# A change to a kernel

A Trainium2 kernel in raw Bass. Each change is traced through the code before it is run; then its result is given, and at the end why.

## The inputs

From the reference program:

~~~python
kernel_name = 'mk_audio_tower_d1_tok_audfeat768_r4_c3646a'
~~~

The reference program's inputs, by name, type and shape:

~~~text
x: float32 [128, 256, 8]
L0_tok_W: float32 [192, 128]
L0_tok_b: float32 [192]
L0_attn_W_attn: float32 [192, 576]
L0_attn_b_attn: float32 [576]
L0_attn_W_proj: float32 [192, 192]
L0_attn_b_proj: float32 [192]
L0_ffn_enc_w: float32 [192, 64]
L0_ffn_enc_b: float32 [64]
L0_ffn_sw_w: float32 [64, 8]
L0_ffn_sw_b: float32 [8]
L0_ffn_w1: float32 [8, 192, 64]
L0_ffn_b1: float32 [8, 64]
L0_ffn_w2: float32 [8, 64, 192]
L0_ffn_b2: float32 [8, 192]
~~~

## The kernel

This version passes the check below.

~~~python
from contextlib import ExitStack
import concourse.bass as bass
from concourse import mybir
F32 = mybir.dt.float32
F16 = mybir.dt.float16
BF16 = mybir.dt.bfloat16
ALU = mybir.AluOpType
ACT = mybir.ActivationFunctionType
AX_X = mybir.AxisListType.X
ds = bass.ds
P = 128
B, T_IN, C_IN = 128, 256, 8
STRIDE = 8
CH = STRIDE * C_IN
T = T_IN // STRIDE - 1
TP = 32
D = 192
H, HD = 12, 16
HA, HB = 8, 4
NB = P // TP
NG = B // NB
NPAIR = NG // 2
NBLK = NG // 4
E, R = 8, 64
ER = E * R
WS = 64.0
EPS = 1e-5
MASKED = -1e30
OFF = 32768.0 * WS
PW = 2 * P
BW = 4 * P
FIRST = D + 7
LATER = 1168
def audio_tower(nc, x, tok_w, first_rows, qkv_w, proj_w, later_rows, w1, w2, out):
    x_rows = x.rearrange("b (c t) f -> (b c) (t f)", t=STRIDE).rearrange("(g p) f -> p g f", p=P)
    with ExitStack() as ctx:
        def sb(name, shape, dt=F32):
            return ctx.enter_context(nc.sbuf_tensor(name, shape, dt))
        def sem(name):
            return ctx.enter_context(nc.semaphore(name))
        tok_w_f = sb("tok_w_f", [P, 2, D])
        qkv_w_f = sb("qkv_w_f", [P, 3, 3 * D])
        proj_w_f = sb("proj_w_f", [P, 3, D])
        w1_f = sb("w1_f", [P, 3, ER])
        w2_f = sb("w2_f", [P, 4, D])
        first_f = sb("first_f", [P, FIRST])
        tok_b = first_f[:, 0:D]
        qk_b_f = first_f[:, D:D + 3]
        b1_f = first_f[:, D + 3:D + 7]
        later_f = sb("later_f", [P, LATER])
        proj_b = later_f[:, 0:D]
        sw_b = later_f[:, D:D + E]
        v_b_wide = later_f[:, 200:456].rearrange("p (k c) -> p k c", k=2)
        enc_b_wide = later_f[0:R, 456:584]
        sw_w_f = later_f[0:R, 584:592]
        enc_wt_f = later_f[0:R, 592:976].rearrange("p (k c) -> p k c", k=3)
        b2_f = later_f[0:40, 976:1168]
        qk_b_s = sb("qk_b_s", [P, 3])
        tok_w_h = sb("tok_w_h", [P, 2, D], F16)
        tok_w_l = sb("tok_w_l", [P, 2, D], F16)
        qkv_h = sb("qkv_h", [P, 3, 3 * D], F16)
        qkv_l = sb("qkv_l", [P, 2, 3 * D], F16)
        proj_h = sb("proj_h", [P, 3, D], F16)
        proj_l = sb("proj_l", [P, 2, D], F16)
        w1_h = sb("w1_h", [P, 3, ER], F16)
        w1_l = sb("w1_l", [P, 2, ER], F16)
        w2_h = sb("w2_h", [P, 4, D], F16)
        w2_l = sb("w2_l", [P, 4, D], F16)
        router_f = sb("router_f", [P, 3, E])
        router_h = sb("router_h", [P, 3, E], F16)
        router_l = sb("router_l", [P, 2, E], F16)
        b2_h = sb("b2_h", [40, D], F16)
        b2_parts = sb("b2_parts", [40, D], F16)
        out_b = sb("out_b", [P, D])
        route_b = sb("route_b", [P, E])
        ident = sb("ident", [P, P], F16)
        causal = sb("causal", [P, H, TP], BF16)
        lower = sb("lower", [9, 4, P], BF16)
        pick = sb("pick", [P, E])
        x_f = sb("x_f", [P, NG, CH])
        x_s = sb("x_s", [P, NG, 2, CH], F16)
        xT = sb("xT", [P, PW + 1], F16)
        h_all = sb("h_all", [P, NPAIR, 2, D])
        stats = sb("stats", [P, 2, 2, 6])
        mv = sb("mv", [P, 2, 2, 2])
        var_eps = sb("var_eps", [P, 2, 2])
        half = sb("half", [P, 2])
        rstd = sb("rstd", [P, 2, 2])
        xn_f = sb("xn_f", [P, 2, D])
        xn_s = sb("xn_s", [P, 2, 2, D], F16)
        xnT = sb("xnT", [P, 3, PW], F16)
        qk_s = [sb(f"qk_s{u}", [P, 3, 2, PW], F16) for u in range(2)]
        v_s = [sb(f"v_s{u}", [P, 2, 2, H, HD + 1], F16) for u in range(2)]
        k_a = [sb(f"k_a{u}", [P, 2, HA, PW], F16) for u in range(2)]
        k_b = [sb(f"k_b{u}", [HB * HD, 2, HB, PW], F16) for u in range(2)]
        top = sb("top", [P, 2, H])
        scores = sb("scores", [P, 2, H, TP])
        prob = sb("prob", [P, 2, H, TP])
        probT = sb("probT", [P, 2, TP, H])
        probT_s = sb("probT_s", [P, 2, 2, TP, H], F16)
        p_mem = [sb(f"p_mem{u}", [P, 4 * P * H], F16) for u in range(2)]
        p_bd = [m[:].rearrange("p (g k c h) -> p g k c h", g=2, k=2, h=H) for m in p_mem]
        rden = sb("rden", [P, 2, H])
        y_f = sb("y_f", [P, 2, H, HD])
        y_s = sb("y_s", [P, 2, 2, D], F16)
        yT = sb("yT", [P, 3, PW], F16)
        h = sb("h", [P, 2, D])
        h2 = sb("h2", [P, 2, D])
        spacer = sb("spacer", [P, 1])
        x2_f = sb("x2_f", [P, 2, D])
        x2_s = sb("x2_s", [P, 2, 2, D], F16)
        x2T = sb("x2T", [P, 3, NG * P], F16)
        logit = sb("logit", [P, NG, E])
        l_top = sb("l_top", [P, NG])
        l_exp = sb("l_exp", [P, NG, E])
        l_sum = sb("l_sum", [P, NG])
        p_top = sb("p_top", [P, NG])
        cand = sb("cand", [P, NG, E])
        c_top = sb("c_top", [P, NG])
        onehot = x_s[:].rearrange("p g k c -> p g (k c)")
        ohT = [sb(f"ohT{u}", [64, BW], F16) for u in range(2)]
        g_f = [x_f[:].rearrange("p g c -> p (g c)")[:, u * BW:(u + 1) * BW] for u in range(2)]
        g_h = [m[:, 0:4 * BW].rearrange("p (j c) -> p j c", j=4) for m in p_mem]
        g_l = [m[:, 4 * BW:8 * BW].rearrange("p (j c) -> p j c", j=4) for m in p_mem]
        o_f = [m[:, 8 * BW:8 * BW + 8 * D].bitcast(F32).rearrange("p (g d) -> p g d", g=4) for m in p_mem]
        bank = [ctx.enter_context(nc.psum_tensor(f"bank{i}", [P, 512], F32)) for i in range(8)]
        t0 = bank[0][:].bitcast(F16).rearrange("p (k c) -> p k c", k=4)
        t1 = bank[1][:].bitcast(F16).rearrange("p (k c) -> p k c", k=4)
        hv = bank[2]
        yp = bank[3]
        qk01, qk2 = bank[4], bank[5]
        sc = [bank[6], bank[7]]
        pre = [bank[2], bank[3], bank[4], bank[5]]
        ffn = [bank[6], bank[7]]
        w_load = {n: sem(f"{n}_load") for n in ("tok", "first", "qkv", "later", "ffn")}
        x_load = [sem(f"x_load{i}") for i in range(4)]
        consts = sem("consts")
        zeroed = sem("zeroed")
        zeroed_d = sem("zeroed_d")
        zeroed_x = sem("zeroed_x")
        folded, folded_d = sem("folded"), sem("folded_d")
        split_a = sem("split_a")
        split_d = sem("split_d")
        x_hi = sem("x_hi")
        x_lo = sem("x_lo")
        xT_ps, xT_sb = sem("xT_ps"), sem("xT_sb")
        tok_ps, h_sb = sem("tok_ps"), sem("h_sb")
        bn1, ag1, rs1, xn_sb, xn_hi, xn_lo = (sem(n) for n in ("bn1", "ag1", "rs1", "xn_sb", "xn_hi", "xn_lo"))
        ve1, ve2 = sem("ve1"), sem("ve2")
        xnT_ps, xnT_sb = sem("xnT_ps"), sem("xnT_sb")
        qk_ps, qk_hi, qk_lo = sem("qk_ps"), sem("qk_hi"), sem("qk_lo")
        v_ps, v_hi, v_lo = sem("v_ps"), sem("v_hi"), sem("v_lo")
        k_bd = [sem(f"k_bd{u}") for u in range(2)]
        sc_ps, sc_top, sc_sb = sem("sc_ps"), sem("sc_top"), sem("sc_sb")
        pr_sb, pT_sb, pT_hi, pT_lo, pT_bd = (sem(n) for n in ("pr_sb", "pT_sb", "pT_hi", "pT_lo", "pT_bd"))
        pv_ps, rden_sb, y_sb, y_hi, y_lo = (sem(n) for n in ("pv_ps", "rden_sb", "y_sb", "y_hi", "y_lo"))
        yT_ps, yT_sb = sem("yT_ps"), sem("yT_sb")
        hb_sb, proj_ps, h2_sb, h2_kept = sem("hb_sb"), sem("proj_ps"), sem("h2_sb"), sem("h2_kept")
        bn2, ag2, rs2, x2_sb, x2_hi, x2_lo = (sem(n) for n in ("bn2", "ag2", "rs2", "x2_sb", "x2_hi", "x2_lo"))
        x2T_ps, x2T_sb = sem("x2T_ps"), sem("x2T_sb")
        logit_ps, router_d, router_a = sem("logit_ps"), sem("router_d"), sem("router_a")
        ohT_ps, ohT_sb = sem("ohT_ps"), sem("ohT_sb")
        pre_ps, g_sb, gh_sb, gl_sb = sem("pre_ps"), sem("g_sb"), sem("gh_sb"), sem("gl_sb")
        ffn_ps, o_sb, stored = sem("ffn_ps"), sem("o_sb"), sem("stored")
        X_CUTS = [0, 2, 8, 16, NG]
        def at_least(eng, s, n):
            if not isinstance(n, int) or n > 0:
                eng.wait_ge(s, n)
        def pipeline(eng, step, n, ahead, first, last):
            for t in range(first):
                step(t, t % 2, t // 2)
            with eng.Fori(first // 2, last // 2) as i:
                for u in range(2):
                    step(2 * i + u, u, i)
            for t in range(last, n + ahead):
                step(t, t % 2, t // 2)
        STAGES = 6
        def attention(eng, step):
            pipeline(eng, step, NPAIR, STAGES - 1, STAGES, NPAIR - 2)
        def has(t, lag):
            return not isinstance(t, int) or 0 <= t - lag < NPAIR
        block = ctx.enter_context(nc.Block())
        @block.sync
        def _(sp):
            sp.dma_start(x_f[:, 0:2, :], x_rows[:, 0:2, :]).then_inc(x_load[0], 16)
            sp.dma_start(tok_w_f[:], tok_w).then_inc(w_load["tok"], 16)
            sp.dma_start(first_f[:], first_rows).then_inc(w_load["first"], 16)
            sp.dma_start(x_f[:, 2:8, :], x_rows[:, 2:8, :]).then_inc(x_load[1], 16)
            sp.dma_start(qkv_w_f[:], qkv_w).then_inc(w_load["qkv"], 16)
            sp.dma_start(proj_w_f[:], proj_w).then_inc(w_load["later"], 16)
            sp.dma_start(later_f[:], later_rows).then_inc(w_load["later"], 16)
            for i in range(2, 4):
                a, b = X_CUTS[i], X_CUTS[i + 1]
                sp.dma_start(x_f[:, a:b, :], x_rows[:, a:b, :]).then_inc(x_load[i], 16)
            sp.dma_start(w1_f[:], w1).then_inc(w_load["ffn"], 16)
            sp.dma_start(w2_f[:], w2).then_inc(w_load["ffn"], 16)
            def step(t, u, i):
                if has(t, 3):
                    sp.wait_ge(pT_hi, t - 2)
                    sp.wait_ge(pT_lo, t - 2)
                    for b in range(NB):
                        r = slice(b * TP, (b + 1) * TP)
                        sp.dma_start(p_bd[1 - u][r, :, :, r, :], probT_s[r]).then_inc(pT_bd, 16)
                if has(t, 1):
                    sp.wait_ge(qk_hi, 2 * t)
                    sp.wait_ge(qk_lo, 2 * t)
                    for h in range(HA):
                        r = slice(h * HD, (h + 1) * HD)
                        sp.dma_start(k_a[1 - u][r, :, h, :], qk_s[1 - u][r, 1, :, :]).then_inc(k_bd[1 - u], 16)
                    for h in range(HB):
                        r = slice(h * HD, (h + 1) * HD)
                        s = slice(R + h * HD, R + (h + 1) * HD)
                        sp.dma_start(k_b[1 - u][r, :, h, :], qk_s[1 - u][s, 2, :, :]).then_inc(k_bd[1 - u], 16)
                if has(t, 4):
                    sp.wait_ge(h2_sb, t - 3)
                    sp.dma_start(h_all[:, t - 4], h2[:]).then_inc(h2_kept, 16)
            sp.wait_ge(zeroed, 2)
            sp.wait_ge(zeroed_d, 1)
            attention(sp, step)
            for s in range(NBLK):
                sp.wait_ge(o_sb, s + 1)
                at_least(sp, stored, 16 * NB * s)
                for b in range(NB):
                    dst = out.rearrange("(s g b) t d -> s b t g d", g=4, b=NB)[s, b]
                    sp.dma_start(dst, o_f[s % 2][b * TP:b * TP + T, :, :]).then_inc(stored, 16)
            sp.wait_ge(stored, 16 * NB * NBLK)
        @block.gpsimd
        def _(pool):
            made = [0]
            def make(ins):
                ins.then_inc(consts, 1)
                made[0] += 1
                pool.wait_ge(consts, made[0])
            make(pool.memset(half[:], -0.5))
            make(pool.memset(ident[:], 0.0))
            make(pool.affine_select(out=ident[:], in_=ident[:], compare_op=ALU.not_equal, fill=1.0, base=0,
                                    pattern=[[-1, P]], channel_multiplier=1))
            make(pool.memset(causal[:], 0.0))
            for b in range(NB):
                r = slice(b * TP, (b + 1) * TP)
                make(pool.affine_select(out=causal[r], in_=causal[r], compare_op=ALU.is_ge, fill=MASKED, base=0,
                                        pattern=[[0, H], [-1, TP]], channel_multiplier=1))
            make(pool.memset(lower[:], -OFF))
            make(pool.memset(lower[0:E], 0.0))
            lower_e = lower[0:E].rearrange("e j (k c) -> e j k c", k=2)
            make(pool.affine_select(out=lower_e, in_=lower_e, compare_op=ALU.not_equal, fill=OFF, base=0,
                                    pattern=[[-2, 4], [-1, 2], [0, R]], channel_multiplier=1))
            for u in range(2):
                pool.memset(p_mem[u][:].bitcast(F32), 0.0).then_inc(zeroed, 1)
            def step(t, u, i):
                if has(t, 3):
                    pool.wait_ge(pT_hi, t - 2)
                    pool.tensor_tensor(probT_s[:, :, 1], probT[:], probT_s[:, :, 0], ALU.subtract).then_inc(pT_lo, 1)
                if has(t, 4):
                    pool.wait_ge(y_hi, t - 3)
                    pool.tensor_tensor(y_s[:, :, 1, :], y_f[:].rearrange("p g h d -> p g (h d)"), y_s[:, :, 0, :],
                                       ALU.subtract).then_inc(y_lo, 1)
                if has(t, 0):
                    pool.wait_ge(ve1, t + 1)
                    pool.tensor_tensor(rstd[:, 0, :], var_eps[:, 0, :], half[:], ALU.pow).then_inc(rs1, 1)
                    if isinstance(t, int) and t == 0:
                        pool.wait_ge(folded, 3)
                    pool.tensor_tensor(h_all[:, t], h[:], out_b[:].unsqueeze(1).to_broadcast([P, 2, D]),
                                       ALU.add).then_inc(hb_sb, 1)
                    pool.wait_ge(xn_hi, t + 1)
                    pool.tensor_tensor(xn_s[:, :, 1, :], xn_f[:], xn_s[:, :, 0, :], ALU.subtract).then_inc(xn_lo, 1)
                if has(t, 4):
                    pool.wait_ge(ve2, t - 3)
                    pool.tensor_tensor(rstd[:, 1, :], var_eps[:, 1, :], half[:], ALU.pow).then_inc(rs2, 1)
                    pool.wait_ge(x2_hi, t - 3)
                    pool.tensor_tensor(x2_s[:, :, 1, :], x2_f[:], x2_s[:, :, 0, :], ALU.subtract).then_inc(x2_lo, 1)
            attention(pool, step)
        @block.scalar
        def _(act):
            def hi(dst, src):
                return act.activation(dst, src, ACT.Copy, scale=WS)
            def x_part(i):
                a, b = X_CUTS[i], X_CUTS[i + 1]
                act.wait_ge(x_load[i], 16)
                act.copy(x_s[:, a:b, 0, :], x_f[:, a:b, :]).then_inc(x_hi, 1)
            def setup(t):
                if t == 0:
                    x_part(0)
                    act.wait_ge(w_load["tok"], 16)
                    hi(tok_w_h[:], tok_w_f[:]).then_inc(split_a, 1)
                    x_part(1)
                    act.wait_ge(w_load["first"], 16)
                    hi(qk_b_s[:], qk_b_f).then_inc(split_a, 1)
                    act.wait_ge(w_load["qkv"], 16)
                    hi(qkv_h[:], qkv_w_f[:]).then_inc(split_a, 1)
                if t == 1:
                    act.wait_ge(w_load["later"], 32)
                    hi(proj_h[:], proj_w_f[:]).then_inc(split_a, 1)
                    x_part(2)
                    x_part(3)
                if t == 2:
                    hi(b2_h[0:E], b2_f[0:E])
                    hi(b2_h[32:32 + E], b2_f[32:32 + E]).then_inc(split_a, 1)
                    act.wait_ge(w_load["ffn"], 32)
                    hi(w1_h[:], w1_f[:]).then_inc(split_a, 1)
                if t == 3:
                    hi(w2_h[:], w2_f[:]).then_inc(split_a, 1)
                    act.wait_ge(folded, 3)
                    hi(router_h[:], router_f[:]).then_inc(split_a, 1)
            def x_turned(t):
                act.wait_ge(xT_ps, t + 1)
                at_least(act, tok_ps, t)
                act.copy(xT[:, 0:PW].rearrange("p (g c) -> p g c", g=2),
                         t0[:, 3:4, :].rearrange("p o (g c) -> p (o g) c", g=2)).then_inc(xT_sb, 1)
            def step(t, u, i):
                if isinstance(t, int):
                    setup(t)
                if isinstance(t, int) and t == 0:
                    x_turned(0)
                if has(t, 1):
                    act.wait_ge(xnT_ps, t)
                    at_least(act, v_ps, t - 1)
                    act.copy(xnT[:], t0[:, 0:3, :]).then_inc(xnT_sb, 1)
                if has(t, 2):
                    act.wait_ge(v_ps, t - 1)
                    at_least(act, pv_ps, t - 3)
                    act.copy(v_s[u][:, :, 0, :, 0:HD],
                             hv[:, 0:2 * D].rearrange("p (g h d) -> p g h d", g=2, h=H)).then_inc(v_hi, 1)
                if has(t, 3):
                    act.wait_ge(pT_sb, t - 2)
                    at_least(act, pT_bd, 16 * NB * (t - 3))
                    act.copy(probT_s[:, :, 0], probT[:]).then_inc(pT_hi, 1)
                if has(t, 4):
                    act.wait_ge(y_sb, t - 3)
                    at_least(act, yT_ps, t - 4)
                    act.copy(y_s[:, :, 0, :], y_f[:].rearrange("p g h d -> p g (h d)")).then_inc(y_hi, 1)
                if has(t, 1):
                    w = 1 - u
                    act.wait_ge(qk_ps, 2 * t - 1)
                    for j in range(2):
                        mm = act.activation(qk_s[w][:, j, 0, :], qk01[:, j * PW:(j + 1) * PW], ACT.Identity,
                                            bias=qk_b_s[:, j:j + 1])
                    mm.then_inc(qk_hi, 1)
                    act.wait_ge(qk_ps, 2 * t)
                    act.activation(qk_s[w][:, 2, 0, :], qk2[:, 0:PW], ACT.Identity, bias=qk_b_s[:, 2:3]).then_inc(qk_hi, 1)
                if has(t, -1):
                    x_turned(t + 1)
                if has(t, 5):
                    act.wait_ge(x2T_ps, t - 4)
                    act.copy(x2T[:, :, ds((t - 5) * PW, PW)], t1[:, 0:3, :]).then_inc(x2T_sb, 1)
                if has(t, 0):
                    act.wait_ge(xn_sb, t + 1)
                    at_least(act, xnT_ps, t)
                    act.copy(xn_s[:, :, 0, :], xn_f[:]).then_inc(xn_hi, 1)
                if has(t, 4):
                    act.wait_ge(yT_ps, t - 3)
                    at_least(act, proj_ps, t - 4)
                    act.copy(yT[:], t1[:, 0:3, :]).then_inc(yT_sb, 1)
                if has(t, 2):
                    act.wait_ge(sc_sb, t - 1)
                    at_least(act, pT_sb, t - 2)
                    act.activation(prob[:], scores[:], ACT.Exp, scale=0.25 / (WS * WS)).then_inc(pr_sb, 1)
                if has(t, 4):
                    act.wait_ge(x2_sb, t - 3)
                    at_least(act, x2T_ps, t - 4)
                    act.copy(x2_s[:, :, 0, :], x2_f[:]).then_inc(x2_hi, 1)
            attention(act, step)
            act.wait_ge(router_d, 3)
            act.activation(l_exp[:], l_exp[:], ACT.Exp).then_inc(router_a, 1)
            def ffn_step(s, u, i):
                if not isinstance(s, int) or s < NBLK:
                    act.wait_ge(ohT_ps, s + 1)
                    act.copy(ohT[u][:], t0[0:64, 0:2, :].rearrange("p k c -> p (k c)")).then_inc(ohT_sb, 1)
                    for j in range(4):
                        act.wait_ge(pre_ps, 4 * s + j + 1)
                        at_least(act, gl_sb, 4 * s + j - 1)
                        act.activation(g_f[j % 2], pre[j][:], ACT.Gelu, bias=b1_f[:, j:j + 1], scale=1.0 / WS).then_inc(g_sb, 1)
                        act.activation(g_h[u][:, j, :], pre[j][:], ACT.Gelu, bias=b1_f[:, j:j + 1],
                                       scale=1.0 / WS).then_inc(gh_sb, 1)
            pipeline(act, ffn_step, NBLK, 1, 4, NBLK)
        @block.vector
        def _(dve):
            def lo(dst, src, high):
                return dve.scalar_tensor_tensor(out=dst, in0=src, scalar=WS, in1=high, op0=ALU.mult, op1=ALU.subtract)
            def x_part(i):
                a, b = X_CUTS[i], X_CUTS[i + 1]
                dve.wait_ge(x_hi, i + 1)
                dve.tensor_tensor(x_s[:, a:b, 1, :], x_f[:, a:b, :], x_s[:, a:b, 0, :], ALU.subtract).then_inc(x_lo, 1)
            def setup(t):
                if t == 0:
                    dve.memset(xT[:, PW:PW + 1], 0.0).then_inc(zeroed_x, 1)
                    x_part(0)
                    dve.wait_ge(split_a, 1)
                    lo(tok_w_l[:], tok_w_f[:], tok_w_h[:]).then_inc(split_d, 1)
                    for u in range(2):
                        dve.memset(v_s[u][:, :, 0, :, HD:HD + 1], WS)
                        dve.memset(v_s[u][:, :, 1, :, HD:HD + 1], 0.0)
                    dve.memset(b2_parts[:], 0.0)
                    for u in range(2):
                        dve.memset(k_b[u][:].bitcast(F32), 0.0)
                        mm = dve.memset(k_a[u][:].bitcast(F32), 0.0)
                    mm.then_inc(zeroed_d, 1)
                if t == 1:
                    x_part(1)
                    dve.wait_ge(split_a, 3)
                    lo(qkv_l[:], qkv_w_f[:, 0:2, :], qkv_h[:, 0:2, :]).then_inc(split_d, 1)
                    dve.wait_ge(folded, 1)
                    dve.tensor_copy(router_f[:], sc[0][:, 0:3 * E].rearrange("p (k e) -> p k e", k=3)).then_inc(folded_d, 1)
                    dve.tensor_tensor(out_b[:], sc[1][:, 0:D], proj_b, ALU.add).then_inc(folded, 1)
                    dve.tensor_tensor(route_b[:], sc[1][:, D:D + E], sw_b, ALU.add).then_inc(folded, 1)
                if t == 2:
                    x_part(2)
                    x_part(3)
                    dve.wait_ge(split_a, 4)
                    lo(proj_l[:], proj_w_f[:, 0:2, :], proj_h[:, 0:2, :]).then_inc(split_d, 1)
                if t == 4:
                    dve.wait_ge(split_a, 8)
                    dve.wait_ge(zeroed_d, 1)
                    dve.tensor_copy(b2_parts[0:E], b2_h[0:E]).then_inc(split_d, 1)
                    lo(b2_parts[32:32 + E], b2_f[32:32 + E], b2_h[32:32 + E]).then_inc(split_d, 1)
                    lo(router_l[:], router_f[:, 0:2, :], router_h[:, 0:2, :]).then_inc(split_d, 1)
                    lo(w1_l[:], w1_f[:, 0:2, :], w1_h[:, 0:2, :]).then_inc(split_d, 1)
                if t == 5:
                    lo(w2_l[:], w2_f[:], w2_h[:]).then_inc(split_d, 1)
            def spread(p, k, rows, bn, ag, ve):
                for g in range(2):
                    dve.bn_stats(stats[:, k, g, :], rows[:, g, :]).then_inc(bn, 1)
                dve.wait_ge(bn, 2 * p + 2)
                dve.memset(spacer[:], 0.0)
                for g in range(2):
                    dve.bn_aggr(mv[:, k, g, :], stats[:, k, g, :]).then_inc(ag, 1)
                dve.wait_ge(ag, 2 * p + 2)
                dve.tensor_scalar(var_eps[:, k, :], mv[:, k, :, 1], EPS, None, ALU.add).then_inc(ve, 1)
            def centre(p, k, rows, dst, rs, done):
                dve.wait_ge(rs, p + 1)
                for g in range(2):
                    mm = dve.tensor_scalar(dst[:, g, :], rows[:, g, :], mv[:, k, g, 0:1], rstd[:, k, g:g + 1],
                                           ALU.subtract, ALU.mult)
                mm.then_inc(done, 1)
            def scores_top(p, g):
                s = sc[g][:, 0:H * TP].rearrange("p (h s) -> p h s", h=H)
                dve.wait_ge(sc_ps, 2 * p + g + 1)
                dve.tensor_reduce(top[:, g, :], s, AX_X, ALU.max).then_inc(sc_top, 1)
            def scores_less_top(p, g):
                s = sc[g][:, 0:H * TP].rearrange("p (h s) -> p h s", h=H)
                dve.wait_ge(sc_top, 2 * p + g + 1)
                if g == 0:
                    at_least(dve, pr_sb, p)
                mm = dve.tensor_tensor(scores[:, g], s, top[:, g, :].unsqueeze(2).to_broadcast([P, H, TP]),
                                       ALU.subtract)
                if g == 1:
                    mm.then_inc(sc_sb, 1)
            def step(t, u, i):
                if isinstance(t, int):
                    setup(t)
                if has(t, 3):
                    p = t - 3
                    dve.wait_ge(pr_sb, p + 1)
                    at_least(dve, pT_hi, p)
                    at_least(dve, pT_lo, p)
                    dve.transpose(probT[:].rearrange("p g t h -> p g h t"), prob[:]).then_inc(pT_sb, 1)
                if has(t, 2):
                    dve.wait_ge(v_hi, t - 1)
                    dve.tensor_tensor(v_s[u][:, :, 1, :, 0:HD], hv[:, 0:2 * D].rearrange("p (g h d) -> p g h d", g=2, h=H),
                                      v_s[u][:, :, 0, :, 0:HD], ALU.subtract).then_inc(v_lo, 1)
                if has(t, 4):
                    p = t - 4
                    dve.wait_ge(pv_ps, p + 1)
                    yv = yp[:, 0:2 * H * (HD + 1)].rearrange("p (g h d) -> p g h d", g=2, h=H)
                    dve.reciprocal(rden[:], yv[:, :, :, HD]).then_inc(rden_sb, 1)
                    dve.wait_ge(rden_sb, p + 1)
                    at_least(dve, y_hi, p)
                    at_least(dve, y_lo, p)
                    dve.tensor_tensor(y_f[:], yv[:, :, :, 0:HD], rden[:].unsqueeze(3).to_broadcast([P, 2, H, HD]),
                                      ALU.mult).then_inc(y_sb, 1)
                if has(t, 1):
                    w = 1 - u
                    for j in range(3):
                        if j != 1:
                            dve.wait_ge(qk_hi, 2 * t - 1 + j // 2)
                        src = qk01[:, j * PW:(j + 1) * PW] if j < 2 else qk2[:, 0:PW]
                        mm = dve.scalar_tensor_tensor(out=qk_s[w][:, j, 1, :], in0=src, scalar=qk_b_s[:, j:j + 1],
                                                      in1=qk_s[w][:, j, 0, :], op0=ALU.add, op1=ALU.subtract)
                        if j > 0:
                            mm.then_inc(qk_lo, 1)
                if has(t, 0):
                    dve.wait_ge(tok_ps, t + 1)
                    if isinstance(t, int) and t == 0:
                        dve.wait_ge(w_load["first"], 16)
                    at_least(dve, hb_sb, t)
                    dve.scalar_tensor_tensor(out=h[:], in0=hv[:, 0:2 * D].rearrange("p (g d) -> p g d", g=2),
                                             scalar=1.0 / WS, in1=tok_b.unsqueeze(1).to_broadcast([P, 2, D]),
                                             op0=ALU.mult, op1=ALU.add).then_inc(h_sb, 1)
                    dve.wait_ge(h_sb, t + 1)
                    spread(t, 0, h, bn1, ag1, ve1)
                if has(t, 2):
                    scores_top(t - 2, 0)
                if has(t, 0):
                    at_least(dve, xn_hi, t)
                    at_least(dve, xn_lo, t)
                    centre(t, 0, h, xn_f, rs1, xn_sb)
                if has(t, 2):
                    scores_less_top(t - 2, 0)
                    scores_top(t - 2, 1)
                    scores_less_top(t - 2, 1)
                if has(t, 4):
                    p = t - 4
                    dve.wait_ge(proj_ps, p + 1)
                    dve.wait_ge(hb_sb, p + 1)
                    at_least(dve, h2_kept, 16 * p)
                    dve.scalar_tensor_tensor(out=h2[:], in0=yp[:, 0:2 * D].rearrange("p (g d) -> p g d", g=2),
                                             scalar=1.0 / WS, in1=h_all[:, p], op0=ALU.mult, op1=ALU.add).then_inc(h2_sb, 1)
                    dve.wait_ge(h2_sb, p + 1)
                    spread(p, 1, h2, bn2, ag2, ve2)
                    at_least(dve, x2_hi, p)
                    at_least(dve, x2_lo, p)
                    centre(p, 1, h2, x2_f, rs2, x2_sb)
            attention(dve, step)
            dve.wait_ge(logit_ps, 1)
            dve.wait_ge(h2_kept, 16 * NPAIR)
            dve.scalar_tensor_tensor(out=logit[:], in0=hv[:, 0:NG * E].rearrange("p (g e) -> p g e", e=E), scalar=1.0 / WS,
                                     in1=route_b[:].unsqueeze(1).to_broadcast([P, NG, E]),
                                     op0=ALU.mult, op1=ALU.add).then_inc(router_d, 1)
            dve.wait_ge(router_d, 1)
            dve.tensor_reduce(l_top[:], logit[:], AX_X, ALU.max).then_inc(router_d, 1)
            dve.wait_ge(router_d, 2)
            l_top_w = l_top[:].unsqueeze(2).to_broadcast([P, NG, E])
            dve.tensor_tensor(l_exp[:], logit[:], l_top_w, ALU.subtract).then_inc(router_d, 1)
            dve.tensor_tensor(cand[:], logit[:], l_top_w, ALU.is_equal).then_inc(router_d, 1)
            dve.memset(onehot, 0.0).then_inc(router_d, 1)
            for e in range(E):
                dve.memset(pick[:, e:e + 1], float(E - e)).then_inc(router_d, 1)
            dve.wait_ge(router_d, 5 + E)
            dve.tensor_tensor(cand[:], cand[:], pick[:].unsqueeze(1).to_broadcast([P, NG, E]), ALU.mult).then_inc(router_d, 1)
            dve.wait_ge(router_d, 6 + E)
            dve.tensor_reduce(c_top[:], cand[:], AX_X, ALU.max).then_inc(router_d, 1)
            dve.wait_ge(router_d, 7 + E)
            for c in (0, 32):
                dve.tensor_tensor(onehot[:, :, c:c + E], cand[:], c_top[:].unsqueeze(2).to_broadcast([P, NG, E]),
                                  ALU.is_equal).then_inc(router_d, 1)
            dve.memset(onehot[:, :, E:E + 1], 1.0).then_inc(router_d, 1)
            dve.wait_ge(router_a, 1)
            dve.tensor_reduce(l_sum[:], l_exp[:], AX_X, ALU.add).then_inc(router_d, 1)
            dve.wait_ge(router_d, 11 + E)
            dve.reciprocal(l_top[:], l_sum[:]).then_inc(router_d, 1)
            dve.wait_ge(router_d, 12 + E)
            dve.tensor_scalar(p_top[:], l_top[:], 1.0 / WS, None, ALU.mult).then_inc(router_d, 1)
            dve.wait_ge(router_d, 13 + E)
            def ffn_step(s, u, i):
                if not isinstance(s, int) or s < NBLK:
                    for j in range(4):
                        dve.wait_ge(gh_sb, 4 * s + j + 1)
                        dve.tensor_tensor(g_l[u][:, j, :], g_f[j % 2], g_h[u][:, j, :], ALU.subtract).then_inc(gl_sb, 1)
                if not isinstance(s, int) or s >= 1:
                    q = s - 1
                    at_least(dve, stored, 16 * NB * (q - 1))
                    for g in range(4):
                        if g % 2 == 0:
                            dve.wait_ge(ffn_ps, 2 * q + g // 2 + 1)
                        mm = dve.scalar_tensor_tensor(out=o_f[1 - u][:, g, :], in0=ffn[g // 2][:, (g % 2) * D:(g % 2 + 1) * D],
                                                      scalar=p_top[:, ds(4 * q + g, 1)], in1=h_all[:, ds(2 * q + g // 2, 1), g % 2, :].rearrange("p o d -> p (o d)"),
                                                      op0=ALU.mult, op1=ALU.add)
                    mm.then_inc(o_sb, 1)
            pipeline(dve, ffn_step, NBLK, 1, 4, NBLK)
        @block.tensor
        def _(pe):
            def parts(w_h, w_l):
                return [(0, w_h[:, 0]), (1, w_h[:, 1]), (2, w_h[:, 2]), (0, w_l[:, 0]), (1, w_l[:, 1])]
            def rows_by_weights(dst, actT, c0, w_h, w_l, cols):
                five = parts(w_h, w_l)
                for n, (k, w) in enumerate(five):
                    mm = pe.matmul(dst, actT[:, k, c0:c0 + P], w[:, cols], start=(n == 0), stop=(n == 4))
                return mm
            def turn(bank_t, src, c0):
                for k in range(3):
                    mm = pe.transpose(bank_t[:, k, c0:c0 + P], src[:, k * P:(k + 1) * P], ident[:])
                return mm
            def fold():
                pe.wait_ge(w_load["later"], 32)
                for k in range(3):
                    pe.matmul(sc[0][:, k * E:(k + 1) * E], enc_wt_f[:, k, :], sw_w_f, start=(k == 0), stop=True,
                              skip_group_check=True)
                pe.matmul(sc[1][:, 0:D], v_b_wide[:, 0, :], proj_w_f[:, 0, :], start=True, stop=False, skip_group_check=True)
                pe.matmul(sc[1][:, 0:D], v_b_wide[0:R, 1, :], proj_w_f[0:R, 1, :], start=False, stop=True, skip_group_check=True)
                pe.matmul(sc[1][:, D:D + E], enc_b_wide, sw_w_f, start=False, stop=True,
                          skip_group_check=True).then_inc(folded, 1)
            def turn_x(t):
                if isinstance(t, int):
                    pe.wait_ge(x_lo, 1 if t < 1 else 2 if t < 4 else 4)
                at_least(pe, xnT_sb, t - 1)
                for g in range(2):
                    mm = pe.transpose(t0[:, 3, g * P:(g + 1) * P],
                                      x_s[:, ds(2 * t + g, 1)].rearrange("p o k c -> p (o k c)"), ident[:])
                mm.then_inc(xT_ps, 1)
            def scores_of(u, g):
                pe.matmul(sc[g][:, 0:H * TP], ident[:], causal[:].rearrange("p h s -> p (h s)"), start=True, stop=False,
                          skip_group_check=True)
                for rows, heads, j, k_of in ((slice(0, P), slice(0, HA * TP), 0, k_a), (slice(0, R), slice(HA * TP, H * TP), 2, k_b)):
                    for a, b in ((0, 0), (1, 0), (0, 1)):
                        for c in range(NB):
                            q = slice(g * P + c * TP, g * P + (c + 1) * TP)
                            mm = pe.matmul(sc[g][c * TP:(c + 1) * TP, heads], qk_s[u][rows, j, a, q], k_of[u][:, b, :, q],
                                           start=False, stop=(j == 2 and b == 1), skip_group_check=True)
                mm.then_inc(sc_ps, 1)
            def step(t, u, i):
                if isinstance(t, int) and t == 1:
                    fold()
                if isinstance(t, int) and t == 0:
                    pe.wait_ge(consts, 3)
                    turn_x(0)
                if has(t, 1):
                    pe.wait_ge(xn_hi, t)
                    pe.wait_ge(xn_lo, t)
                    pe.wait_ge(xT_sb, t + 1 if not isinstance(t, int) else min(t + 1, NPAIR))
                    for g in range(2):
                        mm = turn(t0, xn_s[:, g].rearrange("p k d -> p (k d)"), g * P)
                    mm.then_inc(xnT_ps, 1)
                    if isinstance(t, int) and t == 1:
                        pe.wait_ge(split_d, 2)
                    pe.wait_ge(xnT_sb, t)
                    at_least(pe, qk_lo, 2 * (t - 1))
                    for j in range(3):
                        dst = qk01[:, j * PW:(j + 1) * PW] if j < 2 else qk2[:, 0:PW]
                        for n, (k, w) in enumerate(parts(qkv_h, qkv_l)):
                            mm = pe.matmul(dst, w[:, j * P:(j + 1) * P], xnT[:, k, :], start=(n == 0), stop=(n == 4))
                        if j > 0:
                            mm.then_inc(qk_ps, 1)
                if has(t, 0):
                    if isinstance(t, int) and t == 0:
                        pe.wait_ge(split_d, 1)
                        pe.wait_ge(zeroed_x, 1)
                    pe.wait_ge(xT_sb, t + 1)
                    at_least(pe, v_lo, t - 1)
                    for g in range(2):
                        n = 0
                        for w in (tok_w_h, tok_w_l):
                            for half in range(2):
                                mm = pe.matmul(hv[:, g * D:(g + 1) * D], xT[:, g * P + half:g * P + half + P], w[:, half, :],
                                               start=(g == 0 and n == 0), stop=(n == 3), skip_group_check=True)
                                n += 1
                    mm.then_inc(tok_ps, 1)
                if has(t, -1):
                    turn_x(t + 1)
                if has(t, 5):
                    p = t - 5
                    pe.wait_ge(x2_hi, p + 1)
                    pe.wait_ge(x2_lo, p + 1)
                    for g in range(2):
                        mm = turn(t1, x2_s[:, g].rearrange("p k d -> p (k d)"), g * P)
                    mm.then_inc(x2T_ps, 1)
                if has(t, 2):
                    if isinstance(t, int) and t == 2:
                        pe.wait_ge(consts, 8)
                        pe.wait_ge(folded, 3)
                        pe.wait_ge(folded_d, 1)
                    pe.wait_ge(k_bd[u], 16 * (HA + HB) * i)
                    at_least(pe, sc_sb, t - 2)
                    scores_of(u, 0)
                if has(t, 4):
                    p = t - 4
                    pe.wait_ge(y_hi, p + 1)
                    pe.wait_ge(y_lo, p + 1)
                    at_least(pe, x2T_sb, p)
                    for g in range(2):
                        mm = turn(t1, y_s[:, g].rearrange("p k d -> p (k d)"), g * P)
                    mm.then_inc(yT_ps, 1)
                if has(t, 2):
                    scores_of(u, 1)
                if has(t, 4):
                    p = t - 4
                    if isinstance(t, int) and t == 4:
                        pe.wait_ge(split_d, 3)
                    pe.wait_ge(yT_sb, p + 1)
                    for g in range(2):
                        mm = rows_by_weights(yp[:, g * D:(g + 1) * D], yT, g * P, proj_h, proj_l, slice(0, D))
                    mm.then_inc(proj_ps, 1)
                if has(t, 1):
                    pe.wait_ge(h_sb, t + 1 if not isinstance(t, int) else min(t + 1, NPAIR))
                    for g in range(2):
                        mm = rows_by_weights(hv[:, g * D:(g + 1) * D], xnT, g * P, qkv_h, qkv_l, slice(2 * D, 3 * D))
                    mm.then_inc(v_ps, 1)
                if has(t, 3):
                    p = t - 3
                    pe.wait_ge(pT_bd, 16 * NB * (p + 1))
                    at_least(pe, h2_sb, p)
                    pe.wait_ge(v_lo, p + 1)
                    for g in range(2):
                        for h_ in range(H):
                            o = (g * H + h_) * (HD + 1)
                            for n, (a, b) in enumerate(((0, 0), (1, 0), (0, 1))):
                                mm = pe.matmul(yp[:, o:o + HD + 1], p_bd[1 - u][:, g, a, :, h_], v_s[1 - u][:, g, b, h_, :],
                                               start=(g == 0 and h_ == 0 and n == 0), stop=(n == 2), skip_group_check=True)
                    mm.then_inc(pv_ps, 1)
            attention(pe, step)
            pe.wait_ge(split_d, 8)
            pe.wait_ge(consts, 11)
            pe.wait_ge(x2T_sb, NPAIR)
            pe.wait_ge(v_lo, NPAIR)
            for g in range(NG):
                for n, (k, w) in enumerate(parts(router_h, router_l)):
                    mm = pe.matmul(hv[:, g * E:(g + 1) * E], x2T[:, k, g * P:(g + 1) * P], w, start=(g == 0 and n == 0),
                                   stop=(n == 4), skip_group_check=True)
            mm.then_inc(logit_ps, 1)
            pe.wait_ge(router_d, 10 + E)
            def ffn_step(s, u, i):
                if not isinstance(s, int) or s < NBLK:
                    for g in range(4):
                        mm = pe.transpose(t0[:, g // 2, (g % 2) * P:(g % 2 + 1) * P],
                                          onehot[:, ds(4 * s + g, 1), :].rearrange("p o c -> p (o c)"), ident[:])
                    mm.then_inc(ohT_ps, 1)
                    for j in range(4):
                        at_least(pe, gh_sb, 4 * s + j - 3)
                        if j == 0:
                            pe.wait_ge(ohT_sb, s + 1)
                        pe.matmul(pre[j][:], lower[:, j, :], ohT[u][0:9, :], start=True, stop=False)
                        for n, (k, w) in enumerate(parts(w1_h, w1_l)):
                            mm = pe.matmul(pre[j][:], w[:, j * P:(j + 1) * P], x2T[:, k, ds(s * BW, BW)],
                                           start=False, stop=(n == 4))
                        mm.then_inc(pre_ps, 1)
                if not isinstance(s, int) or s >= 1:
                    q = s - 1
                    v = 1 - u
                    pe.wait_ge(gl_sb, 4 * q + 4)
                    at_least(pe, o_sb, q)
                    for g in range(4):
                        dst = ffn[g // 2][:, (g % 2) * D:(g % 2 + 1) * D]
                        c = slice(g * P, (g + 1) * P)
                        pe.matmul(dst, ohT[v][0:40, c], b2_parts[:], start=(g % 2 == 0), stop=False, skip_group_check=True)
                        for j in range(4):
                            pe.matmul(dst, g_h[v][:, j, c], w2_h[:, j, :], start=False, stop=False, skip_group_check=True)
                            pe.matmul(dst, g_l[v][:, j, c], w2_h[:, j, :], start=False, stop=False, skip_group_check=True)
                            mm = pe.matmul(dst, g_h[v][:, j, c], w2_l[:, j, :], start=False, stop=(j == 3), skip_group_check=True)
                        if g % 2:
                            mm.then_inc(ffn_ps, 1)
            pipeline(pe, ffn_step, NBLK, 1, 4, NBLK)
def kernel(x, L0_tok_W, L0_tok_b, L0_attn_W_attn, L0_attn_b_attn, L0_attn_W_proj, L0_attn_b_proj,
           L0_ffn_enc_w, L0_ffn_enc_b, L0_ffn_sw_w, L0_ffn_sw_b, L0_ffn_w1, L0_ffn_b1, L0_ffn_w2, L0_ffn_b2):
    import numpy as np
    import concourse.bacc as bacc
    from concourse.bass_utils import run_bass_kernel_spmd
    def stack(w):
        a = [w[0:64], w[64:128], w[128:192]]
        return np.stack([np.concatenate([a[0], a[1]]), np.concatenate([a[2], a[0]]), np.concatenate([a[1], a[2]])], axis=1)
    inputs = [np.asarray(v) for v in (x, L0_tok_W, L0_tok_b, L0_attn_W_attn, L0_attn_b_attn, L0_attn_W_proj, L0_attn_b_proj,
                                      L0_ffn_enc_w, L0_ffn_enc_b, L0_ffn_sw_w, L0_ffn_sw_b, L0_ffn_w1, L0_ffn_b1, L0_ffn_w2, L0_ffn_b2)]
    x, tok_W, tok_b, W_attn, b_attn, W_proj, b_proj, enc_w, enc_b, sw_w, sw_b, w1, b1, w2, b2 = inputs
    order = np.concatenate([np.arange(0, 128), np.arange(192, 320), np.arange(128, 192), np.arange(320, 384), np.arange(384, 576)])
    halves = [tok_W[:, 0:CH].T, tok_W[:, CH:].T]
    vb = b_attn[384:]
    first = np.zeros((P, FIRST), np.float32)
    first[:, 0:D] = tok_b
    first[:, D:D + 3] = b_attn[order[:384]].reshape(3, P).T
    first[:, D + 3:D + 7] = b1.reshape(4, P).T
    later = np.zeros((P, LATER), np.float32)
    later[:, 0:D] = b_proj
    later[:, D:D + E] = sw_b
    later[:, 200:328] = vb[0:128, None]
    later[0:R, 328:456] = vb[128:192, None]
    later[0:R, 456:584] = enc_b[:, None]
    later[0:R, 584:592] = sw_w
    later[0:R, 592:976] = np.concatenate([stack(enc_w)[:, n].T for n in range(3)], axis=1)
    later[0:E, 976:1168] = b2
    later[32:32 + E, 976:1168] = b2
    arrays = {
        "x": x,
        "tok_w": np.stack([np.concatenate([w, w]) for w in halves], axis=1),
        "first_rows": first,
        "qkv_w": stack(W_attn[:, order]),
        "proj_w": stack(W_proj),
        "later_rows": later,
        "w1": stack(w1.transpose(1, 0, 2).reshape(D, ER)),
        "w2": w2.reshape(4, P, D).transpose(1, 0, 2),
    }
    nc = bacc.Bacc("TRN2", target_bir_lowering=False, num_devices=1)
    feeds, args = {}, []
    for name, a in arrays.items():
        feeds[name + "_dram"] = np.ascontiguousarray(a)
        args.append(nc.dram_tensor(name + "_dram", a.shape, F32, kind="ExternalInput").ap())
    out = nc.dram_tensor("out_dram", (B, T, D), F32, kind="ExternalOutput").ap()
    audio_tower(nc, *args, out)
    result = run_bass_kernel_spmd(nc, [feeds], core_ids=[0])
    return result.results[0]["out_dram"]
~~~

## The check

Each version is built for the chip and then run in the instruction-level simulator with its race detector on. The run must end, and the outputs must be finite and agree with the reference within bounds. A version can fail by a data race, a semaphore race, a deadlock, NaN or inf, wrong values, a read of memory that it has not written, or a refusal by the build. The simulator fills memory that was never written with NaN and refuses most reads of bytes that still belong to an earlier tile. The race detector takes semaphore waits and drains, with what follows from them, as order. Queue order serves between TensorE's matmuls and transposes, except in the row-tile case below; on another engine it does not order a compute instruction's write after an earlier compute instruction's read, whatever the distance. It also counts as data races, when nothing orders them, two engines on one PSUM bank and 32-partition quadrant, reads included; two matmuls from different row tiles of one tiling mode into one bank and quadrant; and two Pool instructions in which different Q7 cores both read or both write the same 16 partitions, the cores being counted from each operand's start partition. A wait on an engine's compute instruction covers its earlier compute instructions. Most reads of SBUF or PSUM bytes last written under another tensor's name are refused, padding included.

## Change 1, to the kernel above

~~~diff
--- before.py
+++ after.py
@@ -195,12 +195,6 @@
             sp.dma_start(w1_f[:], w1).then_inc(w_load["ffn"], 16)
             sp.dma_start(w2_f[:], w2).then_inc(w_load["ffn"], 16)
             def step(t, u, i):
-                if has(t, 3):
-                    sp.wait_ge(pT_hi, t - 2)
-                    sp.wait_ge(pT_lo, t - 2)
-                    for b in range(NB):
-                        r = slice(b * TP, (b + 1) * TP)
-                        sp.dma_start(p_bd[1 - u][r, :, :, r, :], probT_s[r]).then_inc(pT_bd, 16)
                 if has(t, 1):
                     sp.wait_ge(qk_hi, 2 * t)
                     sp.wait_ge(qk_lo, 2 * t)
@@ -214,6 +208,12 @@
                 if has(t, 4):
                     sp.wait_ge(h2_sb, t - 3)
                     sp.dma_start(h_all[:, t - 4], h2[:]).then_inc(h2_kept, 16)
+                if has(t, 2):
+                    sp.wait_ge(pT_hi, t - 1)
+                    sp.wait_ge(pT_lo, t - 1)
+                    for b in range(NB):
+                        r = slice(b * TP, (b + 1) * TP)
+                        sp.dma_start(p_bd[u][r, :, :, r, :], probT_s[r]).then_inc(pT_bd, 16)
             sp.wait_ge(zeroed, 2)
             sp.wait_ge(zeroed_d, 1)
             attention(sp, step)
@@ -248,9 +248,6 @@
             for u in range(2):
                 pool.memset(p_mem[u][:].bitcast(F32), 0.0).then_inc(zeroed, 1)
             def step(t, u, i):
-                if has(t, 3):
-                    pool.wait_ge(pT_hi, t - 2)
-                    pool.tensor_tensor(probT_s[:, :, 1], probT[:], probT_s[:, :, 0], ALU.subtract).then_inc(pT_lo, 1)
                 if has(t, 4):
                     pool.wait_ge(y_hi, t - 3)
                     pool.tensor_tensor(y_s[:, :, 1, :], y_f[:].rearrange("p g h d -> p g (h d)"), y_s[:, :, 0, :],
@@ -258,15 +255,19 @@
                 if has(t, 0):
                     pool.wait_ge(ve1, t + 1)
                     pool.tensor_tensor(rstd[:, 0, :], var_eps[:, 0, :], half[:], ALU.pow).then_inc(rs1, 1)
+                    pool.wait_ge(xn_hi, t + 1)
+                    pool.tensor_tensor(xn_s[:, :, 1, :], xn_f[:], xn_s[:, :, 0, :], ALU.subtract).then_inc(xn_lo, 1)
                     if isinstance(t, int) and t == 0:
                         pool.wait_ge(folded, 3)
                     pool.tensor_tensor(h_all[:, t], h[:], out_b[:].unsqueeze(1).to_broadcast([P, 2, D]),
                                        ALU.add).then_inc(hb_sb, 1)
-                    pool.wait_ge(xn_hi, t + 1)
-                    pool.tensor_tensor(xn_s[:, :, 1, :], xn_f[:], xn_s[:, :, 0, :], ALU.subtract).then_inc(xn_lo, 1)
                 if has(t, 4):
                     pool.wait_ge(ve2, t - 3)
                     pool.tensor_tensor(rstd[:, 1, :], var_eps[:, 1, :], half[:], ALU.pow).then_inc(rs2, 1)
+                if has(t, 2):
+                    pool.wait_ge(pT_hi, t - 1)
+                    pool.tensor_tensor(probT_s[:, :, 1], probT[:], probT_s[:, :, 0], ALU.subtract).then_inc(pT_lo, 1)
+                if has(t, 4):
                     pool.wait_ge(x2_hi, t - 3)
                     pool.tensor_tensor(x2_s[:, :, 1, :], x2_f[:], x2_s[:, :, 0, :], ALU.subtract).then_inc(x2_lo, 1)
             attention(pool, step)
@@ -312,19 +313,11 @@
                     setup(t)
                 if isinstance(t, int) and t == 0:
                     x_turned(0)
-                if has(t, 1):
-                    act.wait_ge(xnT_ps, t)
-                    at_least(act, v_ps, t - 1)
-                    act.copy(xnT[:], t0[:, 0:3, :]).then_inc(xnT_sb, 1)
                 if has(t, 2):
                     act.wait_ge(v_ps, t - 1)
                     at_least(act, pv_ps, t - 3)
                     act.copy(v_s[u][:, :, 0, :, 0:HD],
                              hv[:, 0:2 * D].rearrange("p (g h d) -> p g h d", g=2, h=H)).then_inc(v_hi, 1)
-                if has(t, 3):
-                    act.wait_ge(pT_sb, t - 2)
-                    at_least(act, pT_bd, 16 * NB * (t - 3))
-                    act.copy(probT_s[:, :, 0], probT[:]).then_inc(pT_hi, 1)
                 if has(t, 4):
                     act.wait_ge(y_sb, t - 3)
                     at_least(act, yT_ps, t - 4)
@@ -343,18 +336,26 @@
                 if has(t, 5):
                     act.wait_ge(x2T_ps, t - 4)
                     act.copy(x2T[:, :, ds((t - 5) * PW, PW)], t1[:, 0:3, :]).then_inc(x2T_sb, 1)
+                if has(t, 4):
+                    act.wait_ge(yT_ps, t - 3)
+                    at_least(act, proj_ps, t - 4)
+                    act.copy(yT[:], t1[:, 0:3, :]).then_inc(yT_sb, 1)
                 if has(t, 0):
                     act.wait_ge(xn_sb, t + 1)
                     at_least(act, xnT_ps, t)
                     act.copy(xn_s[:, :, 0, :], xn_f[:]).then_inc(xn_hi, 1)
-                if has(t, 4):
-                    act.wait_ge(yT_ps, t - 3)
-                    at_least(act, proj_ps, t - 4)
-                    act.copy(yT[:], t1[:, 0:3, :]).then_inc(yT_sb, 1)
                 if has(t, 2):
                     act.wait_ge(sc_sb, t - 1)
                     at_least(act, pT_sb, t - 2)
                     act.activation(prob[:], scores[:], ACT.Exp, scale=0.25 / (WS * WS)).then_inc(pr_sb, 1)
+                if has(t, 0):
+                    act.wait_ge(xnT_ps, t + 1)
+                    at_least(act, v_ps, t)
+                    act.copy(xnT[:], t0[:, 0:3, :]).then_inc(xnT_sb, 1)
+                if has(t, 2):
+                    act.wait_ge(pT_sb, t - 1)
+                    at_least(act, pT_bd, 16 * NB * (t - 2))
+                    act.copy(probT_s[:, :, 0], probT[:]).then_inc(pT_hi, 1)
                 if has(t, 4):
                     act.wait_ge(x2_sb, t - 3)
                     at_least(act, x2T_ps, t - 4)
@@ -448,12 +449,6 @@
             def step(t, u, i):
                 if isinstance(t, int):
                     setup(t)
-                if has(t, 3):
-                    p = t - 3
-                    dve.wait_ge(pr_sb, p + 1)
-                    at_least(dve, pT_hi, p)
-                    at_least(dve, pT_lo, p)
-                    dve.transpose(probT[:].rearrange("p g t h -> p g h t"), prob[:]).then_inc(pT_sb, 1)
                 if has(t, 2):
                     dve.wait_ge(v_hi, t - 1)
                     dve.tensor_tensor(v_s[u][:, :, 1, :, 0:HD], hv[:, 0:2 * D].rearrange("p (g h d) -> p g h d", g=2, h=H),
@@ -507,6 +502,14 @@
                                              scalar=1.0 / WS, in1=h_all[:, p], op0=ALU.mult, op1=ALU.add).then_inc(h2_sb, 1)
                     dve.wait_ge(h2_sb, p + 1)
                     spread(p, 1, h2, bn2, ag2, ve2)
+                if has(t, 2):
+                    p = t - 2
+                    dve.wait_ge(pr_sb, p + 1)
+                    at_least(dve, pT_hi, p)
+                    at_least(dve, pT_lo, p)
+                    dve.transpose(probT[:].rearrange("p g t h -> p g h t"), prob[:]).then_inc(pT_sb, 1)
+                if has(t, 4):
+                    p = t - 4
                     at_least(dve, x2_hi, p)
                     at_least(dve, x2_lo, p)
                     centre(p, 1, h2, x2_f, rs2, x2_sb)
@@ -604,12 +607,6 @@
                     pe.wait_ge(consts, 3)
                     turn_x(0)
                 if has(t, 1):
-                    pe.wait_ge(xn_hi, t)
-                    pe.wait_ge(xn_lo, t)
-                    pe.wait_ge(xT_sb, t + 1 if not isinstance(t, int) else min(t + 1, NPAIR))
-                    for g in range(2):
-                        mm = turn(t0, xn_s[:, g].rearrange("p k d -> p (k d)"), g * P)
-                    mm.then_inc(xnT_ps, 1)
                     if isinstance(t, int) and t == 1:
                         pe.wait_ge(split_d, 2)
                     pe.wait_ge(xnT_sb, t)
@@ -674,6 +671,13 @@
                     for g in range(2):
                         mm = rows_by_weights(hv[:, g * D:(g + 1) * D], xnT, g * P, qkv_h, qkv_l, slice(2 * D, 3 * D))
                     mm.then_inc(v_ps, 1)
+                if has(t, 0):
+                    pe.wait_ge(xn_hi, t + 1)
+                    pe.wait_ge(xn_lo, t + 1)
+                    pe.wait_ge(xT_sb, t + 2 if not isinstance(t, int) else min(t + 2, NPAIR))
+                    for g in range(2):
+                        mm = turn(t0, xn_s[:, g].rearrange("p k d -> p (k d)"), g * P)
+                    mm.then_inc(xnT_ps, 1)
                 if has(t, 3):
                     p = t - 3
                     pe.wait_ge(pT_bd, 16 * NB * (p + 1))
~~~

### Trace

1. Hunks in diff order.
- SP: the `p_bd` DMAs move from lag 3 at the step's head to lag 2 at its end; `p_bd[1 - u]` becomes `p_bd[u]`, and the `pT_hi`/`pT_lo` waits become t-1.
- Pool: `pT_lo` goes from lag 3 to lag 2, after `rs2`. `xn_lo` now precedes the `folded` wait and `hb_sb`.
- ACT: the xnT copy goes from lag 1 at the head to lag 0 after Exp. `pT_hi` goes from lag 3 to lag 2 behind it. The yT copy precedes `xn_hi`.
- DVE: the prob transpose goes from lag 3 at the head to lag 2 after the second `spread`; `p` is then set again.
- PE: the xn transposes into `t0` (bank 0) go from lag 1 at the head to lag 0, between the v matmuls and pv; the `xT_sb` wait is t+2.

2. Constants: NG=32, NPAIR=16, STAGES=6. Steps 0..5 are unrolled, the loop covers t=6..13 (i=3..6), and 14..20 follow unrolled. At lag 0, `has` holds for t=0..15; at lag 2 for 2..17. Every `has` is true in the loop, and there t-5>=1 and t+1<=14, so all indices are in range.

3. SP and buffer parity. The pair is t-2, whose parity is u, so `p_bd[u]` is its slot. PE reads pair t-3 from `p_bd[1 - u]`, which is the parity of t-3. At t=2 pair 0 goes to slot 0; at t=3 PE has u=1 and reads slot 0. The counts agree: `pT_bd` is 64 after pair 0, and PE waits `16 * NB * (p + 1)` = 64.

4. Can the earlier DMA of pair p overwrite `p_bd[p%2]` while PE still reads pair p-2? The DMA waits `pT_hi` p+1, incremented in ACT step t=p+2. Earlier in that ACT step stands `at_least(act, pv_ps, t - 3)`, which is p-1, so pairs 0..p-2 have been multiplied. For p=2, t=4 the value is 1, meaning pair 0. In the loop, at t=8, p=6, it is 5, meaning pairs 0..4. The slack is exactly used up, and the line is `at_least(act, pv_ps, t - 3)`.

5. `probT_s` and the DMA semaphore. ACT waits `pT_bd` 64(t-2) before writing pair t-2, so every earlier DMA has read the buffer. Those DMAs waited `pT_lo`, so Pool's read of the high part is also past. Four DMAs share `pT_bd`, and the Trainium skill's DMA page warns that a partial count says nothing. Each wait here is for a full 64-multiple, and the next four cannot issue before ACT has seen the previous total. No mixed count arises.

6. `probT` and `prob`. The DVE transpose of p=t-2 waits `pr_sb` p+1, `pT_hi` p and `pT_lo` p. At t=2 these are 1, 0, 0. Exp waits `pT_sb` t-2, which is the transposes of pairs 0..t-3, before rewriting `prob`. After the transpose, `p = t - 4` is set again under lag 4, so the x2 `centre` keeps its index.

7. PE turn and bank 0. Does the turn of pair t hit a bank ACT is reading? Step t has waited `xnT_sb` t (for t>=1), so the last xnT copy is finished. `xT_sb` t+2 means `x_turned(t+1)` is finished. In the opposite direction, `turn_x(t+1)` waits `xnT_sb` t, again after pair t-1's copy. At t=15 the value is min(17,16)=16; `x_turned` runs for 0..15, so 16 is reached. At loop t=13 it is 15, also reached.

8. xnT in SBUF. The copy of pair t waits `v_ps` t. PE's v of pair t-1 is in step t, after qk of t-1 and before the turn of t, so both readers are covered. qk in step t+1 waits `xnT_sb` t+1. At t=16, qk of pair 15 finds 16 from ACT step 15. At t=0 no `v_ps` wait is emitted.
   xn_s: `xn_hi` waits `xnT_ps` t, the turn of pair t-1; Pool's low part follows `xn_hi` t+1.

9. Start-up: does anything cycle now that PE step 0 needs `xn_lo`?
- PE step 0 does turn_x(0) and tok(0), then `turn_x(1)` waits `x_lo` 2, produced by DVE `setup(1)`.
- DVE step 0 needs only `tok_ps` 1 and `rs1` 1, then reaches setup(1) and `x_part(1)`, where `x_hi` 2 comes from ACT setup(0).
- ACT does `x_turned(1)`, `xn_hi` 1, then waits `xnT_ps` 1.
- Pool does `rs1`, then `xn_lo` 1, and only then waits `folded` 3.
- PE turns, ACT copies, and PE enters step 1 and runs `fold()`, giving `folded` 1. DVE raises it to 3, and Pool does `hb_sb` 1, which DVE step 1 wants before rewriting `h`.
The Pool reordering is what keeps this open.

10. Steady state, t=8.
- PE: qk(7) needs `xnT_sb` 8, from ACT step 7. tok(8) needs `v_lo` 7, from DVE step 8's head. turn_x(9) follows.
- x2 turn(3) needs `x2_hi` and `x2_lo` 4, from the ends of ACT and Pool step 7.
- ACT: v_hi, y_hi, qk, x_turned(9), x2T, yT, `xn_hi`. The yT copy needs PE's yT turn, which needs `y_hi`, `y_lo` and `x2T_sb` 4, all earlier.
- DVE: `centre` needs `rs1` 9; scores of group 1 follow PE's yT turn; h2 needs proj, which needs yT. ACT's yT does not need `xn_sb`, so neither blocks the other.
- ACT Exp follows `sc_sb`. The xnT copy needs PE's turn, which needs `xn_lo` (Pool, before `ve2`) and v(7), which needs `h_sb` 9.
- DVE transposes after Exp, ACT `pT_hi`, Pool `pT_lo` after `rs2`, then `x2_hi`, `x2_lo`.
- PE pv(5) needs `pT_bd` 64*6, from SP step 7, and `h2_sb` 5, from DVE step 8.
- SP: k(7), h2(4), then prob(6). k(7) is first read in PE step 9.
No edge points backward.

11. Same-engine writes after reads that relied on removed waits. DVE rewrites `h`, `mv` and `stats` at t+1 after `centre` read them at t. The chain is `xn_sb`, `xn_hi`, PE turn in step t, tok(t+1), and DVE's wait on `tok_ps` t+2. The turn now stands before that tok even earlier than before. For `h2` at the next pair: `x2_hi`, PE x2 turn, proj, `proj_ps`. Both remain ordered.
    Pool `h_all` against DVE: the `hb_sb` waits stand in both directions.

12. Tail and legality. `ohT` transposes into `t0` follow PE's `xnT_sb` 16 in step 16. `g_h` over `p_mem` follows `pre_ps`, which comes after every pv. `g_f` over `x_f` is unaffected. No operand shape, engine or memory is new, and Pool still touches SBUF only.

13. The riskiest access is the SP DMA into `p_bd[u]` one step earlier, closed by `at_least(act, pv_ps, t - 3)` ahead of `pT_hi`. The start-up path is closed by `xn_lo` preceding the `folded` wait. No fault was found, so the forecast is a pass.

Verdict before the run: it passes the check (chance of passing: 91 in 100).

### Result

The version passed the check.

## Why change 1 passed

A near version deadlocked:

~~~text
DeadlockException: Deadlock detected!
simulate(): machine quiescent with 30 timeline(s) still parked — deadlock:
  core 0 I-1153: parked on SemWait { wait: SyncWait { sync_type: semaphore, id: 113, ant_name: Some("folded"), wait_mode: sem_ge_imm, wait_value: Some(1), wait_reg: None }, receive_overhead_ns: 7 }
  core 0 I-2104: parked on SemWait { wait: SyncWait { sync_type: semaphore, id: 128, ant_name: Some("xn_lo"), wait_mode: sem_ge_imm, wait_value: Some(1), wait_reg: None }, receive_overhead_ns: 12 }
[cut]
~~~

From that version to this one:

~~~diff
--- before.py
+++ after.py
@@ -256,10 +256,10 @@
                     pool.wait_ge(ve1, t + 1)
                     pool.tensor_tensor(rstd[:, 0, :], var_eps[:, 0, :], half[:], ALU.pow).then_inc(rs1, 1)
+                    pool.wait_ge(xn_hi, t + 1)
+                    pool.tensor_tensor(xn_s[:, :, 1, :], xn_f[:], xn_s[:, :, 0, :], ALU.subtract).then_inc(xn_lo, 1)
                     if isinstance(t, int) and t == 0:
                         pool.wait_ge(folded, 3)
                     pool.tensor_tensor(h_all[:, t], h[:], out_b[:].unsqueeze(1).to_broadcast([P, 2, D]),
                                        ALU.add).then_inc(hb_sb, 1)
-                    pool.wait_ge(xn_hi, t + 1)
-                    pool.tensor_tensor(xn_s[:, :, 1, :], xn_f[:], xn_s[:, :, 0, :], ALU.subtract).then_inc(xn_lo, 1)
                 if has(t, 4):
                     pool.wait_ge(ve2, t - 3)
~~~

The change moves PE's turn of pair t from lag 1 to lag 0, so step 0 now needs `pe.wait_ge(xn_lo, t + 1)` before PE can reach `fold()` in step 1. That makes Pool's order at t = 0 the weak place.

Pool must raise `xn_lo` before `pool.wait_ge(folded, 3)`. It does: after `rs1` it waits only `xn_hi` 1, subtracts and increments `xn_lo`. PE then turns pair 0, enters step 1 and runs `fold()`. DVE adds the other two `folded` increments, and Pool goes on to `hb_sb`.

The near version differs only in this order. Its message shows a wait for `xn_lo` at 1, which matches PE in step 0, and a wait for `folded` at 1, which matches DVE in `setup(1)`. Pool's wait on `folded` at 3 is likely in the cut part. Pool waits for `fold()`, PE waits for Pool, and DVE waits for PE.

The original order was safe in the old kernel because PE waited for `xn_lo` in step 1, after `fold()`.

The early DMA into `p_bd[u]` is held by `at_least(act, pv_ps, t - 3)` ahead of `pT_hi`. The rule is in-order waiting on each queue, read from the code and confirmed by the message.

On a chip. No chip run of this version is shown, and a pass in the simulator leaves that open.

The trace in hindsight. The forecast was right. Step 9 decided it: it found that `xn_lo` ahead of the `folded` wait keeps start-up open, which is the fault the near run shows.

One phrase there is false: "DVE step 0 needs only `tok_ps` 1 and `rs1` 1". DVE step 0 also waits `x_hi` 1, `split_a` 1, `w_load["first"]` and its own `h_sb`, `bn1` and `ag1`. None of these depends on `folded`, so the finding stands.

Step 11 has two false phrases. `centre` does not read `stats`: `bn_aggr` does, and DVE's own wait on `ag` orders the next rewrite. The `hb_sb` waits do not stand in both directions, since only DVE waits on `hb_sb`; Pool's read of `h` is ordered by its wait on `ve1`. Both orders hold, so its conclusion stands.

The counts in steps 3, 4, 7, 8 and 10 recount correctly. The pass settles, for the simulator, the reuse of `p_bd` in step 4 and the cycle check in step 10. No step rested on left-out lines.

To carry over. When a software-pipelined stage is pulled into an earlier step, walk the unrolled first steps and check that no engine's one-time setup wait stands ahead of the increment the moved stage now needs, if the engine waiting for that increment produces the setup only after that wait.
